# A change to a kernel

A Trainium2 kernel in Tile for eight cores. Each change is traced through the code before it is run; then its result is given, and at the end why.

## The inputs

From the reference program:

~~~python
kernel_name = 'mk_seq_postln_d1_jaxref_r4_8599d7'
~~~

The reference program's inputs, by name, type and shape, before any split over the cores:

~~~text
L0_attn_x: bfloat16 [8, 1024, 256]
L0_attn_wq: bfloat16 [256, 64]
L0_attn_bq: bfloat16 [64]
L0_attn_wk: bfloat16 [256, 64]
L0_attn_bk: bfloat16 [64]
L0_attn_wv: bfloat16 [256, 64]
L0_attn_bv: bfloat16 [64]
L0_attn_wo: bfloat16 [64, 256]
L0_attn_bo: bfloat16 [256]
L0_ffn_wqkv: bfloat16 [2, 256, 1536]
L0_ffn_q_scale: bfloat16 [2, 64]
L0_ffn_k_scale: bfloat16 [2, 64]
L0_ffn_wo: bfloat16 [2, 512, 256]
L0_ffn_ln_g: bfloat16 [2, 256]
L0_ffn_ln_b: bfloat16 [2, 256]
L0_ffn_w1: bfloat16 [2, 256, 1364]
L0_ffn_b1: bfloat16 [2, 1364]
L0_ffn_w2: bfloat16 [2, 682, 256]
L0_ffn_b2: bfloat16 [2, 256]
~~~

## The kernel

This version passes the check below.

~~~python
import ml_dtypes
import numpy as np
from concourse import mybir
DT = mybir.dt
BF = DT.bfloat16
F32 = DT.float32
AF = mybir.ActivationFunctionType
ALU = mybir.AluOpType
T = 1024
E = 256
CH = [384, 384, 256]
NCH = len(CH)
T0 = [sum(CH[:c]) for c in range(NCH)]
C = max(CH)
NT = C // 128
HID = 682
HT = 6
NEG = -1e30
LNEXP = "natural_log_exp_and_others"
def input_shard_spec():
    return {"L0_attn_x": (("core_a", "core_b", "hbm"), None, None)}
def _consts():
    d = np.arange(0, 64, 2, dtype=np.float64)
    inv = 1.0 / 10000.0 ** (d / 64)
    t = np.arange(T, dtype=np.float64)
    fr = (t[:, None].astype(np.float32) * inv[None, :].astype(np.float32)).astype(np.float64)
    base = (d + 0.4 * 64) / (1.4 * 64)
    power = (t - T // 2) / 64.0
    sc = base[None, :] ** power[:, None]
    cos, sin = np.cos(fr), np.sin(fr)
    tabs = [cos * sc, sin * sc, cos / sc, sin / sc]
    tab = np.stack([np.tile(a.T, (4, 1)) for a in tabs], axis=1)
    tab = tab.reshape(128, 4 * T)
    p = np.arange(128)
    ident = np.eye(128)
    k = p % 64
    off = np.arange(64)
    mask_l = np.where(off[None, :] >= k[:, None], 0.0, NEG)
    mask_r = np.where(off[None, :] <= k[:, None], 0.0, NEG)
    ones_d = np.zeros((128, 32))
    ones_d[:64, :16] = 1
    ones_d[64:, 16:] = 1
    ones_s = np.zeros((128, 32))
    for h in range(4):
        ones_s[32 * h : 32 * h + 32, 8 * h : 8 * h + 8] = 1
    caus = np.where(np.arange(128)[None, :] >= p[:, None], 0.0, NEG)
    shift = (p[:, None] == np.arange(128)[None, :] - 1).astype(np.float64)
    carry = np.zeros((128, 128))
    carry[127, 0] = 1
    unshift = shift.T
    uncarry = carry.T
    misc = np.concatenate(
        [ident, mask_l, mask_r, ones_d, ones_s, caus, shift, carry, unshift, uncarry], axis=1
    )
    return tab.astype(ml_dtypes.bfloat16), misc.astype(ml_dtypes.bfloat16)
def kernel(tc, ins, outs):
    nc = tc.nc
    out = outs[0]
    V, A, G, PE = nc.vector, nc.scalar, nc.gpsimd, nc.tensor
    tab_np, misc_np = _consts()
    tab_d = nc.inline_tensor(tab_np)
    misc_d = nc.inline_tensor(misc_np)
    with (
        tc.sbuf_pool(name="cst", bufs=1) as cst,
        tc.sbuf_pool(name="wrk", bufs=2) as wrk,
        tc.psum_pool(name="ps", bufs=3) as psp,
    ):
        def mm(name):
            return psp.tile([128, 512], F32, name=name, tag="mm")
        x = ins["L0_attn_x"]
        xr = x[0, :, :].rearrange("(t p) e -> p t e", p=128)
        xn = wrk.tile([128, 8, E], BF, name="xn", tag="xn", bufs=1)
        n0 = CH[0] // 128
        misc = cst.tile([128, 960], BF, name="misc")
        nc.scalar.dma_start(out=misc[:], in_=misc_d[:, :])
        nc.sync.dma_start(out=xn[:, 0:n0, :], in_=xr[:, 0:n0, :])
        ident = misc[:, 0:128]
        mask2 = misc[:, 128:256].rearrange("p (s q) -> p s q", s=2)
        ones_d = misc[:, 256:288]
        ones_s = misc[:, 288:320]
        caus = misc[:, 320:448]
        shm, crm, ush, ucr = (misc[:, 448 + 128 * i : 576 + 128 * i] for i in range(4))
        wA = cst.tile([128, 2, 128], BF, name="wA")
        wB = cst.tile([128, 2, 128], BF, name="wB")
        wq_r = ins["L0_attn_wq"][:, :].rearrange("(k p) h -> p k h", p=128)
        wk_r = ins["L0_attn_wk"][:, :].rearrange("(k p) h -> p k h", p=128)
        nc.scalar.dma_start(out=wA[:, :, 0:64], in_=wq_r)
        nc.scalar.dma_start(out=wA[:, :, 64:128], in_=wk_r)
        wv0 = cst.tile([128, 2, 64], BF, name="wv0")
        nc.scalar.dma_start(out=wv0[:], in_=ins["L0_attn_wv"][:, :].rearrange("(k p) h -> p k h", p=128))
        bqk = cst.tile([128, 2], BF, name="bqk")
        bq, bk = ins["L0_attn_bq"], ins["L0_attn_bk"]
        nc.sync.dma_start(out=bqk[0:64, 0:1], in_=bq[:].unsqueeze(1))
        nc.sync.dma_start(out=bqk[64:128, 0:1], in_=bk[:].unsqueeze(1))
        nc.sync.dma_start(out=bqk[0:64, 1:2], in_=bk[:].unsqueeze(1))
        nc.sync.dma_start(out=bqk[64:128, 1:2], in_=bq[:].unsqueeze(1))
        nc.sync.dma_start(out=xn[:, n0:8, :], in_=xr[:, n0:8, :])
        V.tensor_copy(wB[:, :, 0:64], wA[:, :, 64:128])
        V.tensor_copy(wB[:, :, 64:128], wA[:, :, 0:64])
        bqf = cst.tile([128, 2], F32, name="bqf")
        V.tensor_copy(bqf[:], bqk[:])
        woa = cst.tile([65, 257], BF, name="woa")
        V.memset(woa[0:64, 256:257], 0.0)
        V.memset(woa[64:65, 256:257], 1.0)
        nc.sync.dma_start(out=woa[0:64, 0:256], in_=ins["L0_attn_wo"][:, :])
        bvp = cst.tile([64, 65], BF, name="bvp")
        V.memset(bvp[:], 0.0)
        nc.sync.dma_start(out=bvp[:, 64:65], in_=ins["L0_attn_bv"][:].unsqueeze(1))
        bo = cst.tile([65, 256], BF, name="bo")
        nc.sync.dma_start(out=bo[64:65, :], in_=ins["L0_attn_bo"][:].unsqueeze(0))
        wqkv, wqk, w1, w2, wo = [], [], [], [], []
        tab = cst.tile([128, 4, T], BF, name="tab")
        scb = cst.tile([128, 2, 4], BF, name="scb")
        b1b = cst.tile([128, 2, 2, HT], BF, name="b1b")
        G.memset(b1b[:], 0.0)
        lnb = cst.tile([128, 2, 2, 2], BF, name="lnb")
        wst = []
        def load_qkv(l):
            a = wrk.tile([128, 2, 1024], BF, name="wst", tag="wst", bufs=1)
            wr = ins["L0_ffn_wqkv"][l].rearrange("(k p) n -> p k n", p=128)
            nc.sync.dma_start(out=a[:], in_=wr[:, :, 0:1024])
            v = cst.tile([128, 2, 512], BF, name=f"wvl{l}")
            nc.sync.dma_start(out=v[:], in_=wr[:, :, 1024:1536])
            wqkv.append(v)
            b = cst.tile([128, 2, 2, 2, 2, 128], BF, name=f"wqk{l}")
            for qk in range(2):
                for j in range(2):
                    for kh in range(2):
                        src = a[:, kh, 512 * qk + 256 * j : 512 * qk + 256 * j + 256].rearrange("p (h a d) -> p a h d", h=4, a=2)
                        G.tensor_copy(b[:, kh, qk, j].rearrange("p a (h d) -> p a h d", h=4), src)
            wqk.append(b)
        def load_ffn(l):
            a = cst.tile([128, 4, E], BF, name=f"wo{l}")
            nc.sync.dma_start(out=a[:], in_=ins["L0_ffn_wo"][l].rearrange("(k p) n -> p k n", p=128))
            wo.append(a)
            a = cst.tile([128, 2, 2 * HID], BF, name=f"w1{l}")
            nc.sync.dma_start(out=a[:], in_=ins["L0_ffn_w1"][l].rearrange("(k p) n -> p k n", p=128))
            w1.append(a)
            a = cst.tile([128, 6, E], BF, name=f"w2{l}")
            nc.sync.dma_start(out=a[:, 0:5, :], in_=ins["L0_ffn_w2"][l, 0:640].rearrange("(k p) n -> p k n", p=128))
            nc.sync.dma_start(out=a[0:42, 5, :], in_=ins["L0_ffn_w2"][l, 640:682])
            nc.sync.dma_start(out=a[42:43, 5, :], in_=ins["L0_ffn_b2"][l].unsqueeze(0))
            w2.append(a)
        load_qkv(0)
        for g in range(4):
            for qk, nm in enumerate(("L0_ffn_q_scale", "L0_ffn_k_scale")):
                nc.sync.dma_start(
                    out=scb[32 * g : 32 * g + 32, qk, :],
                    in_=ins[nm][:, :].flatten().rearrange("(g d) -> d g", d=32),
                )
        nc.sync.dma_start(out=tab[:], in_=tab_d[:, :].rearrange("p (a t) -> p a t", a=4))
        for l in range(2):
            for ag in range(2):
                o = ag * HID
                nc.sync.dma_start(
                    out=b1b[:, l, ag, 0:5],
                    in_=ins["L0_ffn_b1"][l, o : o + 640].rearrange("(i p) -> p i", p=128),
                )
                nc.sync.dma_start(
                    out=b1b[0:42, l, ag, 5:6], in_=ins["L0_ffn_b1"][l, o + 640 : o + 682].unsqueeze(1)
                )
            nc.sync.dma_start(out=lnb[:, l, 0, :], in_=ins["L0_ffn_ln_g"][l].rearrange("(k p) -> p k", p=128))
            nc.sync.dma_start(out=lnb[:, l, 1, :], in_=ins["L0_ffn_ln_b"][l].rearrange("(k p) -> p k", p=128))
        load_ffn(0)
        load_qkv(1)
        load_ffn(1)
        scf = cst.tile([128, 2, 4], F32, name="scf")
        nscf = cst.tile([128, 2, 4], F32, name="nscf")
        b1f = cst.tile([128, 2, 2, HT], F32, name="b1f")
        lnf = cst.tile([128, 2, 2, 2], F32, name="lnf")
        def small_scales():
            G.tensor_copy(scf[:], scb[:])
            G.tensor_scalar(out=nscf[:], in0=scb[:], scalar1=-1.0, scalar2=None, op0=ALU.mult)
        def small_biases():
            G.tensor_copy(b1f[:], b1b[:])
            G.tensor_copy(lnf[:], lnb[:])
        nhalf = cst.tile([128, 4], F32, name="nhalf")
        V.memset(nhalf[:], -0.5)
        lnr_b = cst.tile([128, 1], F32, name="lnr_b")
        V.memset(lnr_b[:], 0.5 * 17 * float(np.log(2.0)))
        def ln_stats(src, name):
            st = wrk.tile([128, 4, 6], F32, name="st", tag="st")
            mv = wrk.tile([128, 4, 2], F32, name="mv", tag="mv")
            rs = wrk.tile([128, 4], F32, name="rs", tag="rs")
            n = len(src)
            for i, s in enumerate(src):
                V.bn_stats(out=st[:, i, :], in_=s)
                V.bn_aggr(out=mv[:, i, :], in_=st[:, i, :])
            ve = wrk.tile([128, 4], F32, name="ve", tag="ve")
            V.tensor_scalar(out=ve[:, 0:n], in0=mv[:, 0:n, 1], scalar1=1e-5, scalar2=None, op0=ALU.add)
            G.tensor_tensor(out=rs[:, 0:n], in0=ve[:, 0:n], in1=nhalf[:, 0:n], op=ALU.pow)
            return mv, rs
        A.preload_act_table_set(LNEXP)
        X1 = [cst.tile([128, CH[c] // 128, E], BF, name=f"X1_{c}") for c in range(NCH)]
        S = [cst.tile([128, CH[c] // 128, E], BF, name=f"S_{c}") for c in range(NCH)]
        tail = cst.tile([1, NCH, 128], BF, name="tail")
        xT = wrk.tile([128, 2, T], BF, name="xT", tag="xT", bufs=1)
        qkA = cst.tile([128, T], BF, name="qkA")
        qkB = cst.tile([128, T], BF, name="qkB")
        v1 = cst.tile([128, 8, 65], BF, name="v1")
        V.memset(v1[:, :, 64:65], 1.0)
        def l0_bias():
            pb = mm("pb")
            PE.matmul(pb[0:65, 0:256], lhsT=bvp[:], rhs=woa[0:64, 0:256], start=True, stop=True)
            V.tensor_tensor(out=woa[64:65, 0:256], in0=pb[64:65, 0:256], in1=bo[64:65, :], op=ALU.add)
        def l0_proj(c):
            n, t0 = CH[c], T0[c]
            nt, i0 = n // 128, t0 // 128
            for kh in range(2):
                pt = psp.tile([128, 4, 128], BF, name="pt", tag="mm")
                for i in range(nt):
                    PE.transpose(pt[:, i, :], xn[:, i0 + i, 128 * kh : 128 * kh + 128], ident)
                V.tensor_copy(xT[:, kh, t0 : t0 + n], pt[:, 0:nt, :].rearrange("p a b -> p (a b)"))
            for w, dst, bi in ((wA, qkA, 0), (wB, qkB, 1)):
                pq = mm("pq")
                for kh in range(2):
                    PE.matmul(pq[:, 0:n], lhsT=w[:, kh, :], rhs=xT[:, kh, t0 : t0 + n], start=kh == 0, stop=kh == 1)
                A.activation(dst[:, t0 : t0 + n], pq[:, 0:n], AF.Identity, bias=bqf[:, bi : bi + 1])
            yield
            pv = mm("pv")
            for i in range(nt):
                for kh in range(2):
                    PE.matmul(
                        pv[:, 64 * i : 64 * i + 64],
                        lhsT=xT[:, kh, t0 + 128 * i : t0 + 128 * i + 128],
                        rhs=wv0[:, kh, :],
                        start=kh == 0,
                        stop=kh == 1,
                    )
            V.tensor_copy(v1[:, i0 : i0 + nt, 0:64], pv[:, 0 : 64 * nt].rearrange("p (a b) -> p a b", a=nt))
            yield
        def l0_attn(c):
            C, t0 = CH[c], T0[c]
            nt, i0 = C // 128, t0 // 128
            zp = psp.tile([128, 512], F32, name="zp", tag="o", bufs=2)
            nk = i0 + nt
            pend = None
            def av(kt, pp, n):
                PE.matmul(zp[0:65, C - n : C], lhsT=v1[:, kt, :], rhs=pp[:, 0:n], start=kt == 0, stop=kt == nk - 1)
            for kt in range(nk):
                q0 = max(128 * kt, t0)
                n = t0 + C - q0
                sp = mm("sp")
                ks = slice(128 * kt, 128 * kt + 128)
                qs = slice(q0, q0 + n)
                diag = q0 == 128 * kt
                if kt % 2 == 0:
                    PE.matmul(sp[:, 0:n], lhsT=qkB[0:64, ks], rhs=qkA[0:64, qs], start=True, stop=not diag)
                else:
                    PE.matmul(sp[:, 0:n], lhsT=qkA[64:128, ks], rhs=qkB[64:128, qs], start=True, stop=not diag)
                if diag:
                    PE.matmul(sp[:, 0:128], lhsT=ident, rhs=caus, start=False, stop=True)
                pp = wrk.tile([128, 512], BF, name="pp", tag="pp", bufs=4)
                A.activation(pp[:, 0:n], sp[:, 0:n], AF.Exp, scale=0.125)
                if pend is not None:
                    av(*pend)
                pend = (kt, pp, n)
                yield
            av(*pend)
            zs = wrk.tile([65, C], BF, name="zs", tag="zs")
            V.tensor_copy(zs[:], zp[0:65, 0:C])
            us = wrk.tile([128, NT, E], BF, name="us", tag="us", bufs=1)
            rd = wrk.tile([128, 4], F32, name="rd0", tag="rd0")
            for i in range(nt):
                yp = mm("yp")
                PE.matmul(yp[:, 0:257], lhsT=zs[:, 128 * i : 128 * i + 128], rhs=woa[:], start=True, stop=True)
                V.reciprocal(rd[:, i : i + 1], yp[:, 256:257])
                V.scalar_tensor_tensor(
                    out=us[:, i, :], in0=yp[:, 0:256], scalar=rd[:, i : i + 1], in1=xn[:, i0 + i, :],
                    op0=ALU.mult, op1=ALU.add,
                )
            yield
            mv, rs = ln_stats([us[:, i, :] for i in range(nt)], "l0")
            for i in range(nt):
                V.tensor_scalar(
                    out=X1[c][:, i, :], in0=us[:, i, :], scalar1=mv[:, i, 0:1], scalar2=rs[:, i : i + 1],
                    op0=ALU.subtract, op1=ALU.mult,
                )
            G.tensor_copy(S[c][:, :, 0:128], X1[c][:, :, 0:128])
            sh = mm("sh")
            for i in range(nt):
                k = i0 + i
                prev = X1[c][:, i - 1, 128:256] if i else (X1[c - 1][:, CH[c - 1] // 128 - 1, 128:256] if c else None)
                o = sh[:, 128 * i : 128 * i + 128]
                PE.matmul(o, lhsT=shm, rhs=X1[c][:, i, 128:256], start=True, stop=prev is None)
                if prev is not None:
                    PE.matmul(o, lhsT=crm, rhs=prev, start=False, stop=True)
            A.activation(S[c][:, :, 128:256], sh[:, 0:C].rearrange("p (a b) -> p a b", b=128), AF.Copy)
            tl = mm("tl")
            PE.matmul(tl[0:1, 0:128], lhsT=ident[:, 127:128], rhs=X1[c][:, nt - 1, 128:256], start=True, stop=True)
            V.tensor_copy(tail[:, c, :], tl[0:1, 0:128])
            yield
        def make_tabs(l, c):
            res = []
            ts = slice(T0[c], T0[c] + CH[c])
            for qk in range(2):
                ct = wrk.tile([128, 2, CH[c]], BF, name=f"ct{qk}", tag=f"ct{qk}", bufs=2)
                st = wrk.tile([128, 2, CH[c]], BF, name=f"st{qk}", tag=f"st{qk}", bufs=2)
                for h in range(2):
                    V.tensor_scalar(out=ct[:, h, :], in0=tab[:, 2 * qk, ts], scalar1=scf[:, qk, 2 * l + h : 2 * l + h + 1], scalar2=None, op0=ALU.mult)
                    sg = scf if h == 0 else nscf
                    V.tensor_scalar(out=st[:, h, :], in0=tab[:, 2 * qk + 1, ts], scalar1=sg[:, qk, 2 * l + h : 2 * l + h + 1], scalar2=None, op0=ALU.mult)
                res.append((ct, st))
            return res
        KR = [[None] * NCH for _ in range(2)]
        QR = [[None] * NCH for _ in range(2)]
        VV = [[None] * NCH for _ in range(2)]
        OT = [[None] * NCH for _ in range(2)]
        GA = [[None] * NCH for _ in range(2)]
        def transpose_in(src, dst, nt, evac):
            for kh in range(2):
                pt = psp.tile([128, 4, 128], BF, name="pt", tag="mm")
                for i in range(nt):
                    PE.transpose(pt[:, i, :], src[:, i, 128 * kh : 128 * kh + 128], ident)
                evac(dst[:, kh, :], pt[:, 0:nt, :].rearrange("p a b -> p (a b)"), kh)
        def proj(l, c):
            C = CH[c]
            hT = wrk.tile([128, 2, C], BF, name="hT", tag="hT", bufs=3)
            transpose_in(S[c], hT, C // 128, lambda o, i, kh: V.tensor_copy(o, i))
            tabs = make_tabs(l, c)
            yield
            raws = []
            ssq = mm("ssq")
            for qk in range(2):
                raw = wrk.tile([128, 2, 2, C], BF, name="raw", tag="raw", bufs=2)
                sq = wrk.tile([128, 2, 2, C], BF, name="sq", tag="sq", bufs=2)
                for j in range(2):
                    for half in range(2):
                        pq = mm("pq")
                        for kh in range(2):
                            PE.matmul(pq[:, 0:C], lhsT=wqk[l][:, kh, qk, j, half, :], rhs=hT[:, kh, :], start=kh == 0, stop=kh == 1)
                        A.activation(raw[:, j, half, :], pq[:, 0:C], AF.Copy)
                    G.tensor_tensor(out=sq[:, j], in0=raw[:, j], in1=raw[:, j], op=ALU.mult)
                    yield
                raws.append((raw, sq))
            vv = wrk.tile([128, C // 64, 256], BF, name="vv", tag="vv", bufs=3)
            for tp in range(C // 128):
                pv = mm("pv")
                for ti in range(2):
                    t = 2 * tp + ti
                    for kh in range(2):
                        for j in range(2):
                            PE.matmul(
                                pv[64 * j : 64 * j + 64, 256 * ti : 256 * ti + 256],
                                lhsT=hT[:, kh, 64 * t : 64 * t + 64],
                                rhs=wqkv[l][:, kh, 256 * j : 256 * j + 256],
                                start=kh == 0, stop=kh == 1, tile_position=(0, 64 * j),
                            )
                A.activation(vv[:, 2 * tp : 2 * tp + 2, :], pv[:].rearrange("p (a b) -> p a b", a=2), AF.Copy)
                if tp % 2 == 0:
                    yield
            VV[l][c] = vv
            for half in range(2):
                for qk in range(2):
                    for j in range(2):
                        g = 2 * qk + j
                        PE.matmul(ssq[32 * g : 32 * g + 32, 0:C], lhsT=ones_s, rhs=raws[qk][1][:, j, half, :], start=half == 0, stop=half == 1, tile_position=(0, 32 * g))
            sqc = wrk.tile([128, C], F32, name="sqc", tag="sqc", bufs=1)
            V.tensor_scalar(out=sqc[:], in0=ssq[:, 0:C], scalar1=1e-24, scalar2=None, op0=ALU.max)
            lnq = wrk.tile([128, C], F32, name="lnq", tag="lnq", bufs=1)
            A.activation(lnq[:], sqc[:], AF.Ln, scale=float(2.0**17))
            rq = wrk.tile([128, C], BF, name="rq", tag="rq")
            A.activation(rq[:], lnq[:], AF.Exp, scale=-0.5, bias=lnr_b[:])
            yield
            rbs = []
            for qk in range(2):
                rb = wrk.tile([128, 2, C], BF, name="rb", tag="rb")
                for j in range(2):
                    g = 2 * qk + j
                    src = rq[32 * g : 32 * g + 32, :].rearrange("(h r) t -> h r t", r=8)[:, 0:1, :].to_broadcast([4, 32, C])
                    nc.sync.dma_start(out=rb[:, j, :], in_=src)
                rbs.append(rb)
            for qk in range(2):
                ct, st = tabs[qk]
                raw = raws[qk][0]
                t1 = wrk.tile([128, 2, 2, C], BF, name="t1", tag="t1", bufs=1)
                t2 = wrk.tile([128, 2, 2, C], BF, name="t2", tag="t2", bufs=1)
                V.tensor_tensor(out=t1[:], in0=raw[:], in1=ct[:].unsqueeze(1).to_broadcast([128, 2, 2, C]), op=ALU.mult)
                V.tensor_tensor(out=t2[:], in0=raw[:], in1=st[:].unsqueeze(1).to_broadcast([128, 2, 2, C]), op=ALU.mult)
                V.tensor_tensor(out=t1[:, :, 0, :], in0=t1[:, :, 0, :], in1=t2[:, :, 1, :], op=ALU.add)
                V.tensor_tensor(out=t1[:, :, 1, :], in0=t1[:, :, 1, :], in1=t2[:, :, 0, :], op=ALU.add)
                fr = wrk.tile([128, 2, 2, C], BF, name=f"fr{qk}", tag=f"fr{qk}", bufs=2 + qk)
                V.tensor_tensor(out=fr[:], in0=t1[:], in1=rbs[qk][:].unsqueeze(2).to_broadcast([128, 2, 2, C]), op=ALU.mult)
                (QR if qk == 0 else KR)[l][c] = fr
                yield
        WH = {}
        for c in range(NCH):
            for i in range(CH[c] // 64):
                WH[T0[c] // 64 + i] = (c, i)
        def attend(l, c):
            C, t0 = CH[c], T0[c]
            ot = wrk.tile([128, 4, C + 1], BF, name="ot", tag="ot", bufs=3)
            if c == 0:
                G.memset(ot[:, :, 0:1], 0.0)
            else:
                G.tensor_copy(ot[:, :, 0:1], OT[l][c - 1][:, :, CH[c - 1] : CH[c - 1] + 1])
            OT[l][c] = ot
            tiles = list(range(max(0, t0 // 64 - 2), (t0 + C) // 64))
            steps = [tiles[i : i + 2] for i in range(0, len(tiles), 2)]
            for rp in range(2):
                ox = psp.tile([128, 512], F32, name="ox", tag="o", bufs=2)
                oy = psp.tile([128, 512], F32, name="oy", tag="o", bufs=2)
                dps = psp.tile([128, 512], F32, name="dps", tag="d", bufs=1)
                started = set()
                def scores(st):
                    rng = []
                    for t in st:
                        q0 = max(64 * t, t0)
                        q1 = min(64 * t + 192, t0 + C)
                        rng.append((t, q0, q1, q0 - 64 * t))
                    lt = [ti for ti, (t, q0, q1, o) in enumerate(rng) if o == 0]
                    rt = [ti for ti, (t, q0, q1, o) in enumerate(rng) if q1 == 64 * t + 192]
                    sps = [psp.tile([128, 512], F32, name="sps", tag="s", bufs=2) for _ in range(2)]
                    for sp in sps:
                        v = sp[:, 0:384].rearrange("p (t s q) -> p t s q", t=2, s=3)
                        if lt == rt:
                            PE.matmul(
                                v[:, lt[0] : lt[-1] + 1, 0:3:2, :], lhsT=ident,
                                rhs=mask2.unsqueeze(1).to_broadcast([128, len(lt), 2, 64]),
                                start=True, stop=False, skip_group_check=True,
                            )
                        else:
                            first = True
                            for tls, sd in ((lt, 0), (rt, 1)):
                                if tls:
                                    PE.matmul(
                                        v[:, tls[0] : tls[-1] + 1, 2 * sd, :], lhsT=ident,
                                        rhs=mask2[:, sd, :].unsqueeze(1).to_broadcast([128, len(tls), 64]),
                                        start=first, stop=False, skip_group_check=True,
                                    )
                                    first = False
                    for ti, (t, q0, q1, o) in enumerate(rng):
                        n = q1 - q0
                        kc, tl = WH[t]
                        kr = KR[l][kc]
                        for half in range(2):
                            for rj in ((0, 0), (1, 1), (0, 1), (1, 0)):
                                r = 2 * rp + rj[0]
                                j = rj[1]
                                PE.matmul(
                                    sps[rj[0]][64 * j : 64 * j + 64, 192 * ti + o : 192 * ti + o + n],
                                    lhsT=kr[32 * r : 32 * r + 32, j, half, 64 * tl : 64 * tl + 64],
                                    rhs=QR[l][c][32 * r : 32 * r + 32, j, half, q0 - t0 : q1 - t0],
                                    start=False, stop=half == 1 and ti == len(rng) - 1, tile_position=(32 * r, 64 * j),
                                    skip_group_check=True,
                                )
                    pts = []
                    for ri in range(2):
                        p = wrk.tile([128, 2, 192], BF, name="p", tag="p", bufs=6)
                        pf = p[:].rearrange("p a b -> p (a b)")
                        if all(q1 - q0 == 192 for _, q0, q1, _ in rng):
                            A.activation(pf, sps[ri][:, 0:384], AF.Exp, scale=8.0)
                        else:
                            for ti, (t, q0, q1, o) in enumerate(rng):
                                s = slice(192 * ti + o, 192 * ti + o + q1 - q0)
                                A.activation(pf[:, s], sps[ri][:, s], AF.Exp, scale=8.0)
                        pts.append(p)
                    return rng, pts
                def values(rng, pts, last):
                    for ti, (t, q0, q1, o) in enumerate(rng):
                        n = q1 - q0
                        fin_t = last and ti == len(rng) - 1
                        kc, tl = WH[t]
                        vv = VV[l][kc]
                        for ri, j, op in ((0, 0, ox), (1, 1, oy), (0, 1, oy), (1, 0, ox)):
                            r = 2 * rp + ri
                            PE.matmul(
                                op[64 * ri : 64 * ri + 64, q0 - t0 : q1 - t0],
                                lhsT=vv[64 * j : 64 * j + 64, tl, 64 * r : 64 * r + 64],
                                rhs=pts[ri][64 * j : 64 * j + 64, ti, o : o + n],
                                start=(ri, j) not in started, stop=fin_t, tile_position=(64 * j, 64 * ri),
                                skip_group_check=True,
                            )
                            started.add((ri, j))
                    for ti, (t, q0, q1, o) in enumerate(rng):
                        fin_t = last and ti == len(rng) - 1
                        for ri in range(2):
                            PE.matmul(
                                dps[32 * ri : 32 * ri + 32, q0 - t0 : q1 - t0],
                                lhsT=ones_d, rhs=pts[ri][:, ti, o : o + q1 - q0],
                                start=("d", ri) not in started, stop=fin_t, tile_position=(0, 32 * ri),
                                skip_group_check=True,
                            )
                            started.add(("d", ri))
                pend = None
                for st in steps:
                    cur = scores(st)
                    if pend is not None:
                        values(*pend, False)
                    pend = cur
                    yield
                values(*pend, True)
                ld = wrk.tile([64, C], F32, name="ld", tag="ld", bufs=1)
                A.activation(ld[:], dps[0:64, 0:C], AF.Ln)
                rd = wrk.tile([64, C], BF, name="rd", tag="rd")
                A.activation(rd[:], ld[:], AF.Exp, scale=-1.0)
                rdb = wrk.tile([128, 2, C], BF, name="rdb", tag="rdb")
                for j, op in ((0, ox), (1, oy)):
                    src = rd[:].rearrange("(h r) t -> h r t", r=32)[:, 16 * j : 16 * j + 1, :].to_broadcast([2, 64, C])
                    nc.sync.dma_start(out=rdb[:, j, :], in_=src)
                    V.tensor_tensor(out=ot[:, 2 * j + rp, 1 : C + 1], in0=op[:, 0:C], in1=rdb[:, j, :], op=ALU.mult)
                yield
        def residual(c, pair, lhs_rhs):
            py = mm("py")
            for k, i in enumerate(pair):
                PE.matmul(py[:, 256 * k : 256 * k + 256], lhsT=ident, rhs=S[c][:, i, :], start=True, stop=False, skip_group_check=True)
                for half in range(2):
                    o = 128 * i + 1 - half
                    ops = lhs_rhs(o, half)
                    for p, (lhs, rhs) in enumerate(ops):
                        PE.matmul(
                            py[:, 256 * k + 128 * half : 256 * k + 128 * half + 128], lhsT=lhs, rhs=rhs,
                            start=False, stop=p == len(ops) - 1, skip_group_check=True,
                        )
            n = len(pair)
            A.activation(
                S[c][:, pair[0] : pair[0] + n, :], py[:, 0 : 256 * n].rearrange("p (a b) -> p a b", a=n), AF.Copy
            )
        def pairs(c):
            nt = CH[c] // 128
            return [list(range(i, min(i + 2, nt))) for i in range(0, nt, 2)]
        def wo_res(l, c):
            ot = OT[l][c]
            tail_add(c, l, ot, wo[l], [128] * 4)
            for pair in pairs(c):
                residual(c, pair, lambda o, half: [
                    (ot[:, p, o : o + 128], wo[l][:, p, 128 * half : 128 * half + 128]) for p in range(4)
                ])
                yield
        KP = [128] * 5 + [HID - 640]
        def ffn1(l, c):
            C = CH[c]
            nt = C // 128
            mv, rs = ln_stats([S[c][:, i, :] for i in range(nt)], "f")
            hn = wrk.tile([128, nt, E], BF, name="hn", tag="hn", bufs=1)
            for i in range(nt):
                V.tensor_scalar(
                    out=hn[:, i, :], in0=S[c][:, i, :], scalar1=mv[:, i, 0:1], scalar2=rs[:, i : i + 1],
                    op0=ALU.subtract, op1=ALU.mult,
                )
            hT = wrk.tile([128, 2, C], BF, name="hT", tag="hT", bufs=3)
            transpose_in(
                hn, hT, nt,
                lambda o, i, kh: V.tensor_scalar(
                    out=o, in0=i, scalar1=lnf[:, l, 0, kh : kh + 1], scalar2=lnf[:, l, 1, kh : kh + 1],
                    op0=ALU.mult, op1=ALU.add,
                ),
            )
            ga = wrk.tile([128, HT, C + 1], BF, name="ga", tag="ga", bufs=3)
            G.memset(ga[32:64, 5, :], 1.0)
            if c == 0:
                G.memset(ga[:, :, 0:1], 0.0)
            else:
                G.tensor_copy(ga[:, 0:5, 0:1], GA[l][c - 1][:, 0:5, CH[c - 1] : CH[c - 1] + 1])
                G.tensor_copy(ga[0:43, 5, 0:1], GA[l][c - 1][0:43, 5, CH[c - 1] : CH[c - 1] + 1])
            GA[l][c] = ga
            yield
            def up(dst, o, i, m):
                for kh in range(2):
                    PE.matmul(
                        dst[0:m, 0:C], lhsT=w1[l][:, kh, o + 128 * i : o + 128 * i + m], rhs=hT[:, kh, :],
                        start=kh == 0, stop=kh == 1,
                    )
            gls = []
            for i in range(HT):
                m = KP[i]
                pg = mm("pg")
                up(pg, HID, i, m)
                gl = wrk.tile([128, C], BF, name="gl", tag="gl", bufs=HT)
                A.activation(gl[0:m, :], pg[0:m, 0:C], AF.Gelu, bias=b1f[0:m, l, 1, i : i + 1])
                gls.append(gl)
            A.preload_act_table_set(LNEXP)
            yield
            for i in range(HT):
                m = KP[i]
                pa = mm("pa")
                up(pa, 0, i, m)
                V.scalar_tensor_tensor(
                    out=ga[0:m, i, 1 : C + 1], in0=pa[0:m, 0:C], scalar=b1f[0:m, l, 0, i : i + 1], in1=gls[i][0:m, :],
                    op0=ALU.add, op1=ALU.mult,
                )
                if i % 2:
                    yield
        def gk(p):
            return 128 if p < 5 else HID - 640 + 1
        def ffn2(c):
            ga = GA[0][c]
            tail_add(c, 0, ga, w2[0], [gk(p) for p in range(HT)])
            for pair in pairs(c):
                residual(c, pair, lambda o, half: [
                    (ga[0 : gk(p), p, o : o + 128], w2[0][0 : gk(p), p, 128 * half : 128 * half + 128]) for p in range(HT)
                ])
                yield
        def tail_add(c, l, src, w, npart):
            C = CH[c]
            py = mm("pyt")
            n = len(npart)
            for p, m in enumerate(npart):
                PE.matmul(py[0:1, 0:128], lhsT=src[0:m, p, C : C + 1], rhs=w[0:m, p, 128:256], start=p == 0, stop=p == n - 1)
            V.tensor_tensor(out=tail[:, c, :], in0=tail[:, c, :], in1=py[0:1, 0:128], op=ALU.add)
        every = []
        def last_tile(c, i):
            nt = CH[c] // 128
            ga = GA[1][c]
            py = mm("py")
            PE.matmul(py[:, 0:256], lhsT=ident, rhs=X1[c][:, i, :], start=True, stop=False, skip_group_check=True)
            PE.matmul(py[:, 0:128], lhsT=ident, rhs=S[c][:, i, 0:128], start=False, stop=False, skip_group_check=True)
            PE.matmul(py[:, 128:256], lhsT=ush, rhs=S[c][:, i, 128:256], start=False, stop=False, skip_group_check=True)
            if i + 1 < nt:
                PE.matmul(py[:, 128:256], lhsT=ucr, rhs=S[c][:, i + 1, 128:256], start=False, stop=False, skip_group_check=True)
            else:
                PE.matmul(py[:, 128:256], lhsT=ucr[0:1, :], rhs=tail[:, c, :], start=False, stop=False, skip_group_check=True)
            for p in range(HT):
                PE.matmul(
                    py[:, 0:256], lhsT=ga[0 : gk(p), p, 128 * i + 1 : 128 * i + 129], rhs=w2[1][0 : gk(p), p, :],
                    start=False, stop=p == HT - 1, skip_group_check=True,
                )
            st = wrk.tile([128, 6], F32, name="fst", tag="fst")
            mv = wrk.tile([128, 2], F32, name="fmv", tag="fmv")
            ve = wrk.tile([128, 1], F32, name="fve", tag="fve")
            rs = wrk.tile([128, 1], F32, name="frs", tag="frs")
            V.bn_stats(out=st[:], in_=py[:, 0:256])
            V.bn_aggr(out=mv[:], in_=st[:])
            V.tensor_scalar(out=ve[:], in0=mv[:, 1:2], scalar1=1e-5, scalar2=None, op0=ALU.add)
            G.tensor_tensor(out=rs[:], in0=ve[:], in1=nhalf[:, 0:1], op=ALU.pow)
            mine = wrk.tile([128, E], BF, name="mine", tag="mine", bufs=4)
            V.tensor_scalar(
                out=mine[:], in0=py[:, 0:256], scalar1=mv[:, 0:1], scalar2=rs[:], op0=ALU.subtract, op1=ALU.mult
            )
            return mine
        def ffn_out(cc, c, sem):
            for i in range(CH[c] // 128):
                mine = last_tile(c, i)
                ev = every[T0[c] // 128 + i]
                cc.remote_dma_broadcast_einops(ev[:], mine[:], remote_sem=sem, repeat="R p f -> S p R f")
                yield
        def put(cc, c, sem):
            idx = [T0[c] // 128 + i for i in range(CH[c] // 128)]
            cc.wait_inc(sem, 16 * len(idx), acquire=[every[k][:] for k in idx])
            for k in idx:
                nc.sync.dma_start(out=out[:, 128 * k : 128 * k + 128, :].rearrange("r p e -> p r e"), in_=every[k][:])
        def chain(*gens):
            for g in gens:
                yield from g
        def merge(items):
            live = [[g, n, 0] for g, n in items]
            while live:
                it = min(live, key=lambda e: (e[2] + 0.5) / e[1])
                try:
                    next(it[0])
                    it[2] += 1
                except StopIteration:
                    live.remove(it)
        def stage(k, c, cc):
            if k == 0:
                return chain(l0_proj(c), l0_attn(c)), 4 + (T0[c] + CH[c]) // 128
            l = (k - 1) // 3
            k = (k - 1) % 3
            if k == 0:
                return proj(l, c), 10
            if k == 1:
                return chain(attend(l, c), wo_res(l, c)), 12
            if l == 0:
                return chain(ffn1(0, c), ffn2(c)), 7
            return chain(ffn1(1, c), ffn_out(cc, c, sems[c])), 8
        def slot(n, cc=None):
            merge([stage(n - c, c, cc) for c in range(NCH) if 0 <= n - c < 7])
        with tc.manual_schedule(engines={mybir.EngineType.Activation}):
            l0_bias()
            small_scales()
            for n in range(6):
                slot(n)
                if n == 1:
                    small_biases()
            ev_tags = ["xn", "xT", "wst"] + [f"ev{k}" for k in range(3, 8)]
            for k in range(8):
                every.append(wrk.tile([128, 8, E], BF, name="every", tag=ev_tags[k], bufs=1))
            with tc.collective(replica_groups=[list(range(8))], shared_outs=[e[:] for e in every], sems=NCH) as cc:
                sems = list(cc.sems)
                for n in range(6, 7 + NCH - 1):
                    slot(n, cc)
                for c in range(NCH):
                    put(cc, c, sems[c])
~~~

## The check

Each version is built for the chip and then run in the instruction-level simulator with its race detector on. The run must end, and the outputs must be finite and agree with the reference within bounds. A version can fail by a data race, a semaphore race, a deadlock, NaN or inf, wrong values, a read of memory that it has not written, or a refusal by the build. The simulator fills memory that was never written with NaN and refuses most reads of bytes that still belong to an earlier tile. Tile gives a tile its slot at its first write; tiles of one tag take their slots in the order in which the code first writes them, while other ready work may be reordered; a deadlock over slots is found when the kernel is built. The race detector takes semaphore waits and drains, with what follows from them, as order. Queue order serves between TensorE's matmuls and transposes, except in the row-tile case below; on another engine it does not order a compute instruction's write after an earlier compute instruction's read, whatever the distance. It also counts as data races, when nothing orders them, two engines on one PSUM bank and 32-partition quadrant, reads included; two matmuls from different row tiles of one tiling mode into one bank and quadrant; and two Pool instructions in which different Q7 cores both read or both write the same 16 partitions, the cores being counted from each operand's start partition. A wait on an engine's compute instruction covers its earlier compute instructions. Most reads of SBUF or PSUM bytes last written under another tensor's name are refused, padding included.

## Change 1, to the kernel above

~~~diff
--- before.py
+++ after.py
@@ -665,7 +665,7 @@
             return chain(ffn1(1, c), ffn_out(cc, c, sems[c])), 8
         def slot(n, cc=None):
             merge([stage(n - c, c, cc) for c in range(NCH) if 0 <= n - c < 7])
-        with tc.manual_schedule(engines={mybir.EngineType.Activation}):
+        with tc.manual_schedule():
             l0_bias()
             small_scales()
             for n in range(6):
~~~

### Trace

1. One hunk. `with tc.manual_schedule(engines={mybir.EngineType.Activation}):` becomes `with tc.manual_schedule():`. No buffer, bank, shape or index is altered. The issue order of every instruction in the block is touched, so every rotating tag used there: `mm` (3), `o` (2), `d` (1), `s` (2), `p` (6), `pp` (4), `raw` (2).

2. Meaning of the argument. With the set, ScalarE alone was held to written order. Without it, the natural reading is that no engine is excepted, so TensorE, VectorE, GpSimd and the sync queue also follow written order. The default is not printed; a default naming no engine would make the call empty. The rest takes the first reading.

3. Is written order itself safe for data? Every producer is written before its consumer, so dependencies alone form no cycle. The remaining question is slots: at no point of the written order may an instruction need a slot that only later work on the same engine frees, since that work cannot then move ahead to free it.

4. Tag `mm`: `pq`, `pv`, `sp`, `py` and `pt` are each written and evacuated between two yields. `ssq = mm("ssq")` is called early, but its first matmul comes after the `vv` loop, with the `sqc` read before the next yield. It holds no slot across a yield, so three slots suffice.

5. Tags `s`, `p`, `pp`: `scores` writes two `sps` and evacuates both at once. `p` has two pairs live at most in written order, 4 of 6. `pp` holds at most two. `raw` and `sq` hold two, with one `proj` per slot(n) call. These close.

6. Tag `o`, bufs 2: `zp` in `l0_attn` lives across yields, and so do `ox` and `oy` in `attend`. Can these meet? slot(2) merges c=0 stage 2 (attend(0,0), weight 12), c=1 stage 1 (proj, weight 10), c=2 stage 0 (l0, weight 4 + 1024/128 = 12). Slots 0 and 1 contain no `attend`, so nothing of this kind arises earlier.

7. Merge keys (done+0.5)/weight start at 0.042, 0.05, 0.042. Ties take the first item, so attend's step k (A#k) always comes just before l0's step k (Z#k).

8. A: tiles 0..5 give three pairs. For rp=0, A#1 scores, A#2 scores and first values, A#3 likewise, A#4 final values and the `ot` multiplies. For rp=1 the same is A#5 to A#8. So ox0 and oy0 are live from A#2 to A#4, ox1 and oy1 from A#6 to A#8.

9. Z: Z#1 and Z#2 are `l0_proj`. Z#3 is kt=0, with nothing pending. Z#4 is kt=1 and runs `av(0)`, the first write of `zp`. nk = 6+2 = 8, so kt=7 is Z#10; the last `av` and `V.tensor_copy(zs[:], zp[0:65, 0:C])` are in Z#11. `zp` is live from Z#4 to Z#11.

10. Together: after A#4 both slots can be freed. Z#4 gives one to `zp`. A#6 runs `((0, 0, ox), (1, 1, oy), ...)`: the first matmul gives ox1 the other slot; the second is the first write of oy1, and no slot is free. `zp` frees only after the `av` matmuls of Z#6 to Z#11, all later on TensorE. ox1 needs its later `values` matmuls of A#6 to A#8, also behind. TensorE waits on itself.

11. How does the earlier version escape the same count of three? TensorE was free there: the `ox` and `dps` matmuls can go on without `oy`, the first `ot` multiply frees ox1, and oy1 takes its slot. ScalarE's order does not prevent this: `ld` needs only `dps`, and six `p` slots hold all three pairs. The escape needs TensorE and VectorE to depart from written order, because the `oy` matmuls are written among the `ox` ones.

12. Slot(1) pairs proj(0,0) with l0 of c=1: only `zp` on `o`, no conflict. The `rb` and `rdb` DMAs on the sync queue are written after their sources, so they add no cycle.

13. Weighing: no new operand or unordered access appears. The `o` shortage at A#6 of slot(2) is certain under full written order and independent of timing; a deadlock over slots is found at build, before any simulation. The remaining doubt is the unprinted default. The forecast is a deadlock.

Verdict before the run: it deadlocks (chance of passing: 7 in 100).

### Result

The version deadlocked.

~~~text
concourse.bass_interp.DeadlockException: Deadlock detected!
Tile oy_765 (needed by I-830, InstMatmult from kernel.py::467) is waiting for a slot of tag 'o' of pool 'ps' (bufs=2); all of that tag's slots are held by ox_764, zp_713.
If the tiles on a line above must be live at the same time, raise bufs= for their tag or give some of them another tag.
Core 0, ins I-831, InstMatmult from kernel.py::467 deadlocked waiting for instruction I-830, InstMatmult from kernel.py::467 to start in instruction I-831
Core 0, ins I-832, InstMatmult from kernel.py::467 deadlocked waiting for instruction I-831, InstMatmult from kernel.py::467 to start in instruction I-832
Core 0, ins I-836, InstMatmult from kernel.py::467 deadlocked waiting for instruction I-833, InstMatmult from kernels/tile_own_9
~~~

## Trying a fix

Step 10 found this: oy_765 is oy1, I-830 its first matmul; ox_764 and zp_713 are ox1 and zp, holding tag o's two slots. Tag o needs three banks. PSUM is full at 3+2+1+2, so mm, one live tile in written order, gives one up.

~~~diff
--- before.py
+++ after.py
@@ -64,5 +64,5 @@
         tc.sbuf_pool(name="cst", bufs=1) as cst,
         tc.sbuf_pool(name="wrk", bufs=2) as wrk,
-        tc.psum_pool(name="ps", bufs=3) as psp,
+        tc.psum_pool(name="ps", bufs=2) as psp,
     ):
         def mm(name):
@@ -233,5 +233,5 @@
             C, t0 = CH[c], T0[c]
             nt, i0 = C // 128, t0 // 128
-            zp = psp.tile([128, 512], F32, name="zp", tag="o", bufs=2)
+            zp = psp.tile([128, 512], F32, name="zp", tag="o", bufs=3)
             nk = i0 + nt
             pend = None
@@ -399,6 +399,6 @@
             steps = [tiles[i : i + 2] for i in range(0, len(tiles), 2)]
             for rp in range(2):
-                ox = psp.tile([128, 512], F32, name="ox", tag="o", bufs=2)
-                oy = psp.tile([128, 512], F32, name="oy", tag="o", bufs=2)
+                ox = psp.tile([128, 512], F32, name="ox", tag="o", bufs=3)
+                oy = psp.tile([128, 512], F32, name="oy", tag="o", bufs=3)
                 dps = psp.tile([128, 512], F32, name="dps", tag="d", bufs=1)
                 started = set()
~~~

Slot(2) is the only slot that merges `l0_attn` with `attend`, and three `o` slots hold zp, ox1 and oy1. The total stays 2+3+1+2 = 8 banks. Each `mm` tile, `ssq` included, is written and evacuated before another is first written, so two slots serve. In SBUF the tightest tags, `vv` and `fr1`, hold at most two live tiles in three slots. The main doubt is a second fault in the collective part that the build had not reached. Chance of passing: 85 in 100.

The patched version passed the check.

The pass confirms that three `o` slots close the deadlock under `tc.manual_schedule()`, and that two `mm` slots do for the build; it was not run on a chip. The patch cures the fault and keeps the change whole. It gives up the third `mm` bank and the overlap it allows. Taking `l0_attn` out of the merge with `attend` in slot(2) is another place to mend, untested. The forecast's "the tightest tags, `vv` and `fr1`" leaves out others that do fill all their slots, such as `gl` with six of six, and `raw`, `sq` and `rb` with two of two each.

## Why change 1 failed

The check states the rule that decides: a tile takes its slot at its first write, and first writes within a tag follow the code. Under `tc.manual_schedule()` TensorE also keeps written order, so work written behind a blocked first write cannot free a holder. Before the change only ScalarE was held, and TensorE could issue later ready matmuls, finish `ox` and free its slot for `oy`, so three tiles could share two slots.

On a chip. The build stops while the instructions are being ordered, so no program exists and nothing reaches a chip.

The trace in hindsight. The forecast was right, and by the real cause. Step 10 decided it, and the turns in steps 7 to 9 recount correctly. Step 11 is false in part: "The escape needs TensorE and VectorE to depart from written order". The `ox` multiply is written before the `oy` multiply, and no earlier VectorE instruction needs `oy` or the finished `zp`, so TensorE alone must depart. Its route through `ox` is possible; which tile is in fact freed first there no run shows. Step 2 guessed the unprinted default; the wait of I-832 on I-831 bears it out for TensorE, not for the other engines. Step 1 calls its list "every rotating tag used there", but it leaves out `sq`, `hT`, `vv`, `ot` and others. Its "issue order of every instruction in the block is touched" is also too wide, since ScalarE was held to written order before the change. The patched version passed with only slot counts altered, which agrees with step 3: apart from slots, the written order is safe.

To carry over. When a change widens manual scheduling from one engine to the default, walk the written order of each newly held engine, here TensorE, through each rotating tag: merged generators may hold more live tiles than `bufs` allows, which earlier only reordering resolved.
